# A change to a kernel

A Trainium2 kernel in Tile for eight cores. Each change is traced through the code before it is run; then its result is given, and at the end why.

## The inputs

From the reference program:

~~~python
kernel_name = 'mk_recurrent_d1_jaxref_r4_aa4fe6'
_drawn_inputs = setup_float32
def setup_float32(seed: int=0):
    np.random.seed(seed)
    _w = jnp.asarray
    def _L0_attn_setup():
        import jax, jax.numpy as jnp
        import numpy as np
        D_MODEL = 512
        N_HEADS = 16
        SEQ_LEN = 512
        BATCH = 2
        BIAS_MAX = 8.0
        def alibi_bias(n_heads, seq_len, dtype):
            pos = jnp.arange(1 - seq_len, 1, dtype=dtype)
            m = jnp.arange(1, n_heads + 1, dtype=dtype) * (BIAS_MAX / n_heads)
            slopes = 1.0 / 2.0 ** m
            return pos[None, :] * slopes[:, None]
        key = jax.random.key(0)
        k1, k2, k3 = jax.random.split(key, 3)
        s = 1.0 / np.sqrt(D_MODEL)
        x = jax.random.normal(k1, (BATCH, SEQ_LEN, D_MODEL), dtype=jnp.float32)
        Wqkv = jax.random.normal(k2, (3 * D_MODEL, D_MODEL), dtype=jnp.float32) * s
        b_qkv = jnp.zeros((3 * D_MODEL,), dtype=jnp.float32)
        Wout = jax.random.normal(k3, (D_MODEL, D_MODEL), dtype=jnp.float32) * s
        b_out = jnp.zeros((D_MODEL,), dtype=jnp.float32)
        return {'x': x, 'Wqkv': Wqkv, 'b_qkv': b_qkv, 'Wout': Wout, 'b_out': b_out}
    _L0_attn_in = _L0_attn_setup()
    def _L0_ffn_setup():
        import jax, jax.numpy as jnp
        import numpy as np
        DIM = 512
        HIDDEN = 2048
        NUM_EXPERTS = 2
        BATCH, SEQ = (4, 256)
        key = jax.random.key(0)
        k1, k2, k3, k4 = jax.random.split(key, 4)
        x = jax.random.normal(k1, (BATCH, SEQ, DIM), dtype=jnp.float32)
        w_router = jax.random.normal(k2, (NUM_EXPERTS, DIM), dtype=jnp.float32) * (1.0 / np.sqrt(DIM))
        w_fc = jax.random.normal(k3, (NUM_EXPERTS, HIDDEN, DIM), dtype=jnp.float32) * (1.0 / np.sqrt(DIM))
        w_proj = jax.random.normal(k4, (NUM_EXPERTS, DIM, HIDDEN), dtype=jnp.float32) * (1.0 / np.sqrt(HIDDEN))
        return {'x': x, 'w_router': w_router, 'w_fc': w_fc, 'w_proj': w_proj}
    _L0_ffn_in = _L0_ffn_setup()
    _d = {'L0_attn_x': _L0_attn_in['x'], 'L0_attn_Wqkv': _L0_attn_in['Wqkv'], 'L0_attn_b_qkv': _L0_attn_in['b_qkv'], 'L0_attn_Wout': _L0_attn_in['Wout'], 'L0_attn_b_out': _L0_attn_in['b_out'], 'L0_ffn_w_router': _L0_ffn_in['w_router'], 'L0_ffn_w_fc': _L0_ffn_in['w_fc'], 'L0_ffn_w_proj': _L0_ffn_in['w_proj']}
    _x0 = _d['L0_attn_x']
    _d['L0_attn_x'] = jax.random.normal(jax.random.fold_in(jax.random.key(0), 1), (8, 512, 512), dtype=_x0.dtype)
    del _x0
    return _d
def setup_float32(seed=0):
    import zlib
    import numpy as np
    out = dict(_drawn_inputs(seed))
    spreads = {'L0_attn_b_qkv': (0.0, 0.1), 'L0_attn_b_out': (0.0, 0.1)}
    factors = {}
    for name, (base, spread) in spreads.items():
        noise = np.random.default_rng([zlib.crc32(name.encode()), seed]).standard_normal(out[name].shape)
        drawn = base * np.exp(spread * noise) if base else spread * noise
        out[name] = jnp.asarray(drawn.astype(out[name].dtype))
    for name, factor in factors.items():
        out[name] = (out[name] * factor).astype(out[name].dtype)
    return out
def setup_inputs():
    return {k: jnp.asarray(v).astype(jnp.bfloat16) for k, v in setup_float32(0).items()}
~~~

## The kernel

This version passes the check below.

~~~python
import numpy as np
import concourse.bass as bass
from concourse import mybir
from concourse.kernels.custom_comms.operand import get_peer_info
from concourse.libnrt import PhysicalAddress
from concourse.replica_groups import logical_to_physical_core_id
BF = mybir.dt.bfloat16
F32 = mybir.dt.float32
F16 = mybir.dt.float16
I32 = mybir.dt.int32
ACT = mybir.ActivationFunctionType
ALU = mybir.AluOpType
AX = mybir.AxisListType
ET = mybir.EngineType
H = 16
NS = 576
def input_shard_spec():
    return {"L0_attn_x": (("core_a", "core_b", "hbm"), None, None)}
def _qwidth(h):
    return 128 if h < 2 else 256 if h < 4 else 512
def _exp_pieces():
    cols, table = {}, []
    for h in range(H):
        slope = 2.0 ** (-(h + 1) * 0.5)
        R = _qwidth(h)
        for kt in range(4):
            for a in range(0, 512, R):
                if a + R <= 128 * kt:
                    continue
                cols[h, kt, a] = len(table)
                k = 128 * kt + np.arange(128)
                table.append(slope * (k - (a + R / 2)))
    return cols, np.stack(table, 1).astype(np.float32)
EXP = {0: 0, 1: 0, 3: 1, 4: 1}
SLOT = {0: 0, 1: 128, 3: 320, 4: 448}
TBLK = {0: [0, 4], 1: [0, 1, 3, 4], 2: [0, 1, 2, 3, 4], 3: [0, 1, 2, 3, 4]}
def kernel(tc, ins, outs):
    nc = tc.nc
    x, wqkv, bqkv = ins["L0_attn_x"], ins["L0_attn_Wqkv"], ins["L0_attn_b_qkv"]
    wout, bout = ins["L0_attn_Wout"], ins["L0_attn_b_out"]
    wr, wfc, wproj = ins["L0_ffn_w_router"], ins["L0_ffn_w_fc"], ins["L0_ffn_w_proj"]
    out = outs[0]
    V, S, G, PE = nc.vector, nc.scalar, nc.gpsimd, nc.tensor
    ecols, etab = _exp_pieces()
    NE = etab.shape[1]
    p = np.arange(128)
    tok = p[:, None] + 128 * np.arange(4)[None, :]
    blk = np.stack([p, 128 + p, 256 + p % 64, 320 + p, 448 + p], 1)
    thr = np.tile(64.0 * np.arange(9)[None, :], (128, 1))
    slopes = np.tile((2.0 ** (-0.5 * np.arange(1, 17)))[None, :], (128, 1))
    f32c = np.concatenate([etab, 575.0 - tok, blk, thr, slopes, tok], 1).astype(np.float32)
    f16c = np.concatenate([np.eye(128), (p[:, None] < p[None, :])], 1).astype(np.float16)
    f32d = nc.inline_tensor(f32c, name="f32c")
    f16d = nc.inline_tensor(f16c, name="f16c")
    from contextlib import ExitStack
    with ExitStack() as st:
        cst = st.enter_context(tc.sbuf_pool(name="cst", bufs=1))
        wrk = st.enter_context(tc.sbuf_pool(name="wrk", bufs=2))
        psum = st.enter_context(tc.psum_pool(name="psum", bufs=1))
        def ps(tag, bufs, dtype=F32, shape=(128, 512)):
            return psum.tile(list(shape), dtype, name=tag, tag=tag, bufs=bufs)
        x_sb = cst.tile([128, 4, 512], BF, name="x_sb")
        for t in range(4):
            (nc.sync if t % 2 == 0 else S).dma_start(out=x_sb[:, t, :], in_=x[0, t * 128 : (t + 1) * 128, :])
        fc = cst.tile([128, f32c.shape[1]], F32, name="fc")
        hc = cst.tile([128, f16c.shape[1]], F16, name="hc")
        bqk = cst.tile([8, 128], BF, name="bqk")
        wr2 = cst.tile([2, 512], BF, name="wr2")
        brow = cst.tile([1, 1024], BF, name="brow")
        idb = cst.tile([128, 128], BF, name="idb")
        pm = cst.tile([2, 128], BF, name="pm")
        ones16 = cst.tile([128, 128], F16, name="ones16")
        onesb = cst.tile([128, 128], BF, name="onesb")
        zrow = cst.tile([128, 512], BF, name="zrow")
        sched = tc.manual_schedule(engines={ET.PE, ET.Pool, ET.SP})
        sched.__enter__()
        G.dma_start(out=wr2[:], in_=wr[:, :])
        G.dma_start(out=bqk[:], in_=bqkv[0:1024].rearrange("(t p) -> t p", p=128))
        G.memset(pm[:], 1.0)
        G.affine_select(out=pm[:], in_=pm[:], pattern=[[0, 128]], compare_op=ALU.is_ge, fill=-1.0, base=0, channel_multiplier=-1)
        G.memset(idb[:], 1.0)
        G.affine_select(out=idb[:], in_=idb[:], pattern=[[1, 128]], compare_op=ALU.is_equal, fill=0.0, base=0, channel_multiplier=-1)
        G.dma_start(out=brow[:, 0:512], in_=bqkv[1024:1536].unsqueeze(0))
        G.dma_start(out=hc[:], in_=f16d[:, :])
        G.dma_start(out=fc[:], in_=f32d[:, :])
        G.dma_start(out=brow[:, 512:1024], in_=bout[:].unsqueeze(0))
        G.memset(onesb[:], 1.0)
        G.memset(ones16[:], 1.0)
        G.memset(zrow[:], 0.0)
        keep = cst.tile([128, 1], F32, name="keep")
        G.memset(keep[:], 1.0)
        ebias = fc[:, 0:NE]
        c575 = fc[:, NE : NE + 4]
        cblk = fc[:, NE + 4 : NE + 9]
        cthr = fc[:, NE + 9 : NE + 18]
        cslope = fc[:, NE + 18 : NE + 34]
        cqpos = fc[:, NE + 34 : NE + 38]
        id16 = hc[:, 0:128]
        tri16 = hc[:, 128:256]
        epst = cst.tile([128, 1], F32, name="epst")
        V.memset(epst[:], 1e-5)
        warm = cst.tile([128, 512], BF, name="warm")
        V.memset(warm[:], 0.0)
        wact = cst.tile([128, 1], F32, name="wact")
        S.activation(out=wact[:], in_=epst[:], func=ACT.Sqrt)
        woT = cst.tile([128, 4, 512], BF, name="woT")
        wfT = cst.tile([128, 2 * 4 * 2048], BF, name="wfT")
        wpT = cst.tile([128, 2 * 16 * 512], BF, name="wpT")
        xs = cst.tile([128, 4, NS], BF, name="xs")
        qT_all = cst.tile([128, 2048], BF, name="qT")
        kT_all = cst.tile([128, 2048], BF, name="kT")
        qT = [qT_all[:, g * 512 : g * 512 + 512] for g in range(4)]
        kT = [kT_all[:, g * 512 : g * 512 + 512] for g in range(4)]
        v_sb = cst.tile([128, 4, 512], BF, name="v_sb")
        s_sb = cst.tile([128, 4, 512], BF, name="s_sb")
        ctxT_all = cst.tile([128, 2048], BF, name="ctxT")
        ctxT = [ctxT_all[:, g * 512 : g * 512 + 512] for g in range(4)]
        ppT = [cst.tile([128, 512], BF, name=f"ppT{b}") for b in range(5)]
        hw = cst.tile([128, 4], F32, name="hw")
        early = late = cst
        dpool = st.enter_context(tc.tile_pool(name="dram", bufs=1, space=bass.MemoryType.DRAM))
        xs_d = dpool.tile([NS, 512], BF, name="xs_d")
        r0 = cst.tile([128, 4096], BF, name="r0", tag="r0")
        r1 = cst.tile([128, 4096], BF, name="r1", tag="r1")
        wqT = [v.rearrange("p (k n) -> p k n", k=4) for v in (r0[:, 0:2048], r0[:, 2048:4096], r1[:, 0:2048])]
        xnTa = r1[:, 2048:4096].rearrange("p (k n) -> p k n", k=4)
        for i, a, b in ((0, 128, 256), (1, 128, 256), (2, 0, 512), (0, 256, 512), (1, 256, 512), (0, 0, 128), (1, 0, 128)):
            nc.sync.dma_start_transpose(out=wqT[i][:, :, a:b], in_=wqkv[i * 512 + a : i * 512 + b, :])
        wf4 = wfT[:].rearrange("p (e k n) -> p e k n", e=2, k=4)
        wp4 = wpT[:].rearrange("p (e j n) -> p e j n", e=2, j=16)
        def load_fc(e):
            for q in range(4):
                r = slice(q * 512, q * 512 + 512)
                nc.sync.dma_start_transpose(out=wf4[:, e, :, r], in_=wfc[e, r, :])
        def load_proj(e, qs=(0, 1, 2, 3)):
            for q in qs:
                r = slice(q * 512, q * 512 + 512)
                nc.sync.dma_start_transpose(out=wp4[:, e, q * 4 : q * 4 + 4, :], in_=wproj[e, :, r])
        load_fc(0)
        xn = early.tile([128, 4, 512], BF, name="xn")
        mv = early.tile([128, 4, 2], F32, name="mv")
        rstd = early.tile([128, 4], F32, name="rstd")
        for i in range(9):
            w = ps("av", 2)
            PE.matmul(w[:], lhsT=warm[:, 0:128], rhs=warm[:], start=True, stop=True)
        wdp = ps("s", 4)
        PE.matmul(wdp[:], lhsT=pm[:], rhs=wr2[:], start=True, stop=True)
        wd = wdp[:]
        bvb = cst.tile([128, 512], BF, name="bvb")
        bob = cst.tile([128, 512], BF, name="bob")
        bqkT = cst.tile([128, 8], F32, name="bqkT")
        def bn(t):
            st6 = wrk.tile([128, 6], F32, name="st6")
            V.bn_stats(out=st6[:], in_=x_sb[:, t, :])
            V.bn_aggr(out=mv[:, t, :], in_=st6[:])
            S.activation(out=rstd[:, t : t + 1], in_=mv[:, t, 1:2], func=ACT.Sqrt, bias=epst[:])
        tps = {}
        def norm(t):
            V.reciprocal(out=rstd[:, t : t + 1], in_=rstd[:, t : t + 1])
            V.tensor_scalar(
                out=xn[:, t, :], in0=x_sb[:, t, :], scalar1=mv[:, t, 0:1], scalar2=rstd[:, t : t + 1],
                op0=ALU.subtract, op1=ALU.mult,
            )
            tps[t] = tp = ps("hp", 2, BF)
            for k in range(4):
                PE.transpose(tp[:, k * 128 : (k + 1) * 128], xn[:, t, k * 128 : (k + 1) * 128], idb[:])
            for i in range(2):
                w = ps("av", 2)
                PE.matmul(w[:], lhsT=warm[:, 0:128], rhs=warm[:], start=True, stop=True)
        def tcopy(t):
            S.copy(out=xnTa[:, :, t * 128 : (t + 1) * 128], in_=tps[t][:].rearrange("p (k q) -> p k q", k=4))
        dl = early.tile([128, 4], F32, name="dl")
        e0 = early.tile([128, 4], F16, name="e0")
        ne0 = early.tile([128, 4], F32, name="ne0")
        sc = early.tile([128, 5], F32, name="sc")
        sci = early.tile([128, 5], I32, name="sci")
        eoi = cst.tile([128, 10], I32, name="eoi")
        sc16 = early.tile([128, 4], F16, name="sc16")
        dn = early.tile([128, 1], F32, name="dn")
        with tc.manual_schedule(engines={ET.DVE, ET.Activation}):
            bn(0)
            bn(1)
            norm(0)
            bn(2)
            tcopy(0)
            norm(1)
            bn(3)
            tcopy(1)
            norm(2)
            tcopy(2)
            norm(3)
            tcopy(3)
            for t in range(4):
                junk = wrk.tile([128, 512], F32, name="th")
                V.scalar_tensor_tensor(
                    out=junk[:], in0=x_sb[:, t, :], scalar=mv[:, t, 0:1], in1=wd[:], op0=ALU.subtract, op1=ALU.mult,
                    accum_out=dl[:, t : t + 1],
                )
            S.activation(out=wact[:], in_=rstd[:, 3:4], func=ACT.Exp)
            V.tensor_tensor(out=dl[:], in0=dl[:], in1=rstd[:], op=ALU.mult)
            V.tensor_scalar(out=e0[:], in0=dl[:], scalar1=0.0, scalar2=None, op0=ALU.is_ge)
            V.tensor_scalar(out=ne0[:], in0=dl[:], scalar1=0.0, scalar2=None, op0=ALU.is_lt)
            V.tensor_tensor(out=sc[:, 0:4], in0=ne0[:], in1=c575, op=ALU.mult)
        bps = ps("av", 2, BF)
        PE.transpose(bps[:, 0:8], bqk[:], idb[0:8, 0:8])
        V.tensor_copy(out=bqkT[:], in_=bps[:, 0:8])
        bb = ps("av", 2)
        PE.matmul(bb[:], lhsT=onesb[0:1, :], rhs=brow[:, 0:512], start=True, stop=True)
        S.copy(out=bvb[:], in_=bb[:])
        def val(t):
            a = ps("av", 2)
            for k in range(4):
                PE.matmul(a[:], lhsT=xnTa[:, k, t * 128 : (t + 1) * 128], rhs=wqT[2][:, k, :], start=k == 0, stop=k == 3)
            V.tensor_tensor(out=v_sb[:, t, :], in0=a[:], in1=bvb[:], op=ALU.add)
        def qk(g, parts=(0, 1)):
            for which in parts:
                dst = (qT, kT)[which]
                a = ps("hp", 2)
                o = g * 128
                for k in range(4):
                    PE.matmul(a[:], lhsT=wqT[which][:, k, o : o + 128], rhs=xnTa[:, k, :], start=k == 0, stop=k == 3)
                bc = bqkT[:, which * 4 + g : which * 4 + g + 1]
                V.tensor_scalar(out=dst[g], in0=a[:], scalar1=bc, scalar2=None, op0=ALU.add)
        def reload():
            with tc.If(emid == 1):
                nc.sync.dma_start(out=wfT[:, 0:8192], in_=wfT[:, 8192:16384])
                nc.sync.dma_start(out=wpT[:, 0:8192], in_=wpT[:, 8192:16384])
        scale = 32.0 ** -0.5
        fsum = cst.tile([128, 9], F32, name="fsum")
        pts = {}
        later = []
        def do_later(n):
            for f, c in later[:n]:
                f(c)
            del later[:n]
        pending = []
        def flush():
            while pending:
                pt = pending.pop()
                G.affine_select(
                    out=pt[:, :, 0:128], in_=pt[:, :, 0:128], pattern=[[0, 4], [1, 128]], compare_op=ALU.is_ge, fill=0.0,
                    base=0, channel_multiplier=-1,
                )
        def scores(g, kt):
            flush()
            q0 = 128 * kt
            pt = late.tile([128, 4, 512 - q0], BF, name=f"pt{kt}", bufs=2)
            sps = [ps("s", 4) for i in range(4)]
            for i in range(4):
                r = slice(32 * i, 32 * i + 32)
                PE.matmul(sps[i][:, q0:512], lhsT=kT[g][r, q0 : q0 + 128], rhs=qT[g][r, q0:512], start=True, stop=True)
            for i in range(4):
                h = 4 * g + i
                R = _qwidth(h)
                for a in range(0, 512, R):
                    lo, hi = max(a, q0), a + R
                    if hi <= lo:
                        continue
                    c = ecols[h, kt, a]
                    S.activation(
                        out=pt[:, i, lo - q0 : hi - q0], in_=sps[i][:, lo:hi], func=ACT.Exp, bias=ebias[:, c : c + 1], scale=scale
                    )
            pending.append(pt)
            pts[g, kt] = pt
        def av(g):
            flush()
            cp = ps("av", 2)
            dp = ps("av", 2)
            for kt in range(4):
                for i in range(4):
                    r = slice(32 * i, 32 * i + 32)
                    PE.matmul(dp[r, 128 * kt : 512], lhsT=onesb[:, 0:32], rhs=pts[g, kt][:, i, :], start=kt == 0, stop=kt == 3, tile_position=(0, 32 * i))
            for kt in range(4):
                for i in range(4):
                    h = 4 * g + i
                    r = slice(32 * i, 32 * i + 32)
                    PE.matmul(cp[r, 128 * kt : 512], lhsT=v_sb[:, kt, h * 32 : h * 32 + 32], rhs=pts[g, kt][:, i, :], start=kt == 0, stop=kt == 3, tile_position=(0, 32 * i))
            dsb = wrk.tile([128, 512], F32, name="dsb")
            csb = wrk.tile([128, 512], F32, name="csb")
            S.activation(out=dsb[:], in_=dp[:], func=ACT.Copy, accum_out=fsum[:, g : g + 1])
            S.copy(out=csb[:], in_=cp[:])
            def piece(c):
                r = slice(c * 128, c * 128 + 128)
                V.reciprocal(out=dsb[:, r], in_=dsb[:, r])
                G.tensor_tensor(out=ctxT[g][:, r], in0=csb[:, r], in1=dsb[:, r], op=ALU.mult)
            def total(c):
                junk = wrk.tile([128, 512], F32, name="csb")
                S.activation(out=junk[:], in_=dsb[:], func=ACT.Copy, accum_out=fsum[:, 4 + g : 5 + g])
            later.extend((piece, c) for c in range(4))
            later.append((total, 0))
        def exact_attention():
            iok = wrk.tile([128, 512], F32, name="th")
            G.iota(iok[:], pattern=[[1, 512]], base=0, channel_multiplier=0, allow_small_or_imprecise_dtypes=True)
            with tc.For_i(0, 4, 1) as g:
                kst = wrk.tile([128, 512], BF, name="lr", tag="lr")
                V.tensor_copy(out=kst[:], in_=kT_all[:, bass.ds(g * 512, 512)])
                vst = wrk.tile([128, 4, 128], BF, name="lm", tag="lm")
                V.tensor_copy(out=vst[:], in_=v_sb[:, :, bass.ds(g * 128, 128)])
                slp = wrk.tile([128, 4], F32, name="slp")
                V.tensor_copy(out=slp[:], in_=cslope[:, bass.ds(g * 4, 4)])
                with tc.For_i(0, 4, 1) as qt:
                    qst = wrk.tile([128, 128], BF, name="qst")
                    V.tensor_copy(out=qst[:], in_=qT_all[:, bass.ds(g * 512 + qt * 128, 128)])
                    qp = wrk.tile([128, 1], F32, name="qp")
                    V.tensor_copy(out=qp[:], in_=cqpos[:, bass.ds(qt, 1)])
                    cp = ps("av", 2)
                    for i in range(4):
                        r = slice(32 * i, 32 * i + 32)
                        sp = ps("s", 4)
                        PE.matmul(sp[:], lhsT=qst[r, :], rhs=kst[r, :], start=True, stop=True)
                        bt = wrk.tile([128, 512], F32, name="dsb")
                        V.tensor_scalar(out=bt[:], in0=iok[:], scalar1=qp[:], scalar2=-1e30, op0=ALU.is_gt, op1=ALU.mult)
                        V.scalar_tensor_tensor(out=bt[:], in0=iok[:], scalar=slp[:, i : i + 1], in1=bt[:], op0=ALU.mult, op1=ALU.add)
                        V.scalar_tensor_tensor(out=bt[:], in0=sp[:], scalar=scale, in1=bt[:], op0=ALU.mult, op1=ALU.add)
                        nm = wrk.tile([128, 1], F32, name="nm")
                        V.tensor_reduce(out=nm[:], in_=bt[:], axis=AX.X, op=ALU.max)
                        V.tensor_scalar(out=nm[:], in0=nm[:], scalar1=-1.0, scalar2=None, op0=ALU.mult)
                        den = wrk.tile([128, 1], F32, name="den")
                        S.activation(out=bt[:], in_=bt[:], func=ACT.Exp, bias=nm[:], accum_out=den[:])
                        V.reciprocal(out=den[:], in_=den[:])
                        pn = wrk.tile([128, 512], BF, name="u")
                        V.tensor_scalar(out=pn[:], in0=bt[:], scalar1=den[:], scalar2=None, op0=ALU.mult)
                        tp = ps("hp", 2, BF)
                        for kt in range(4):
                            PE.transpose(tp[:, kt * 128 : kt * 128 + 128], pn[:, kt * 128 : kt * 128 + 128], idb[:])
                        pT = wrk.tile([128, 512], BF, name="pT")
                        S.copy(out=pT[:], in_=tp[:])
                        for kt in range(4):
                            PE.matmul(
                                cp[r, 0:128], lhsT=vst[:, kt, r], rhs=pT[:, kt * 128 : kt * 128 + 128],
                                start=kt == 0, stop=kt == 3, tile_position=(0, 32 * i),
                            )
                    V.tensor_copy(out=ctxT_all[:, bass.ds(g * 512 + qt * 128, 128)], in_=cp[:, 0:128])
        def outproj(t):
            a = ps("s", 4)
            for g in range(4):
                PE.matmul(a[:], lhsT=ctxT[g][:, t * 128 : (t + 1) * 128], rhs=woT[:, g, :], start=g == 0, stop=g == 3)
            V.tensor_tensor(out=s_sb[:, t, :], in0=a[:], in1=bob[:], op=ALU.add)
            V.tensor_scalar(out=s_sb[:, t, :], in0=s_sb[:, t, :], scalar1=hw[:, t : t + 1], scalar2=None, op0=ALU.mult)
        def slots():
            rp = ps("av", 2)
            for t in range(4):
                for tt in range(t + 1):
                    PE.matmul(
                        rp[:, t : t + 1], lhsT=tri16 if tt == t else ones16[:], rhs=e0[:, tt : tt + 1], start=tt == 0, stop=tt == t
                    )
            for tt in range(4):
                PE.matmul(rp[:, 4:5], lhsT=ones16[:], rhs=e0[:, tt : tt + 1], start=tt == 0, stop=tt == 3)
            V.tensor_tensor(out=sc[:, 0:4], in0=sc[:, 0:4], in1=rp[:, 0:4], op=ALU.add)
            V.tensor_tensor(out=sc[:, 4:5], in0=cblk[:, 0:1], in1=rp[:, 4:5], op=ALU.add)
            V.tensor_copy(out=sci[:], in_=sc[:])
            eo = early.tile([128, 9], F32, name="eo")
            V.tensor_scalar(out=eo[:], in0=cthr, scalar1=rp[:, 4:5], scalar2=8192.0, op0=ALU.is_ge, op1=ALU.mult)
            V.tensor_copy(out=eoi[:, 0:9], in_=eo[:])
            V.tensor_scalar(out=eoi[:, 9:10], in0=cthr[:, 4:5], scalar1=rp[:, 4:5], scalar2=None, op0=ALU.is_ge)
            V.tensor_scalar(out=dn[:], in0=rp[:, 4:5], scalar1=256.0, scalar2=None, op0=ALU.subtract)
            V.tensor_tensor(out=dn[:], in0=dn[:], in1=dn[:], op=ALU.mult)
            V.tensor_scalar(out=fsum[:, 8:9], in0=dn[:], scalar1=4096.5, scalar2=1e30, op0=ALU.is_gt, op1=ALU.mult)
            V.tensor_copy(out=sc16[:], in_=sc[:, 0:4])
            scat = []
            for t in range(5):
                scat.append(G.indirect_dma_start(
                    out=xs_d[:, :], out_offset=bass.IndirectOffsetOnAxis(ap=sci[0 : 128 if t < 4 else 64, t : t + 1], axis=0),
                    in_=xn[:, t, :] if t < 4 else zrow[0:64, :], in_offset=None,
                ))
            for i in range(5):
                for j in range(i):
                    tc.declare_no_dep(scat[i].ins, scat[j].ins, reason="every slot is written once")
        with tc.manual_schedule(engines={ET.DVE}):
            qk(1, (0,))
            slots()
            qk(1, (1,))
        val(0)
        scores(1, 0)
        val(1)
        val(2)
        scores(1, 1)
        qk(2)
        scores(1, 2)
        val(3)
        scores(1, 3)
        qk(3)
        scores(2, 0)
        qk(0)
        av(1)
        scores(2, 1)
        load_proj(0, (0,))
        nc.sync.dma_start_transpose(out=xs[:, :, :], in_=xs_d[:, :])
        load_proj(0, (1, 2, 3))
        load_fc(1)
        load_proj(1)
        nc.sync.dma_start_transpose(out=woT[:, :, :], in_=wout[:, :])
        emid = nc.values_load(
            eoi[0:1, 9:10], engines=[ET.SP], min_val=0, max_val=1, skip_runtime_bounds_check_because="a comparison result",
        )
        scb = early.tile([128, 4, 128], F16, name="scb")
        G.tensor_copy(out=scb[:], in_=sc16[:].unsqueeze(2).to_broadcast([128, 4, 128]))
        def unpermuter():
            ab = early.tile([128, 4], F32, name="ab")
            V.tensor_scalar(out=ab[:], in0=dl[:], scalar1=-1.0, scalar2=None, op0=ALU.mult)
            V.tensor_tensor(out=ab[:], in0=ab[:], in1=dl[:], op=ALU.min)
            S.activation(out=ab[:], in_=ab[:], func=ACT.Exp)
            V.tensor_scalar(out=ab[:], in0=ab[:], scalar1=2.0, scalar2=2.0, op0=ALU.mult, op1=ALU.add)
            V.reciprocal(out=hw[:], in_=ab[:])
            bb = ps("av", 2)
            PE.matmul(bb[:], lhsT=onesb[0:1, :], rhs=brow[:, 512:1024], start=True, stop=True)
            S.copy(out=bob[:], in_=bb[:])
            srp = ps("av", 2)
            for t in range(4):
                PE.matmul(srp[:, t * 128 : (t + 1) * 128], lhsT=scb[:, t, :], rhs=id16, start=True, stop=True)
            srow = early.tile([128, 512], F16, name="srow")
            V.tensor_copy(out=srow[:], in_=srp[:])
            for b in range(5):
                V.tensor_scalar(out=ppT[b][:], in0=srow[:], scalar1=cblk[:, b : b + 1], scalar2=None, op0=ALU.is_equal)
        big = cst
        recv = []
        for i in range(4):
            rt = cst.tile([128, 4096 if i < 2 else 3584], BF, name=f"r{i}", tag=f"r{i}")[:, 0:3584]
            recv.append(rt.rearrange("p (r d) -> p r d", r=7) if i < 2 else rt.rearrange("p (r t d) -> p r t d", r=7, t=2))
        ysb, asb, yps = {}, {}, {}
        y_all = late.tile([128, 5 * 512], BF, name="y_all")
        for b in range(5):
            ysb[b] = y_all[:, b * 512 : b * 512 + 512]
        def fcg(b, jg):
            if jg == 0:
                asb[b] = late.tile([128, 16, 128], BF, name="a_sb", bufs=2)
            hp = ps("hp", 2)
            for jj in range(4):
                j = jg * 4 + jj
                for k in range(4):
                    PE.matmul(
                        hp[:, jj * 128 : (jj + 1) * 128], lhsT=wf4[:, EXP[b], k, j * 128 : (j + 1) * 128],
                        rhs=xs[:, k, SLOT[b] : SLOT[b] + 128], start=k == 0, stop=k == 3,
                    )
            hv = hp[:].rearrange("p (j q) -> p j q", j=4)
            lr = wrk.tile([128, 4, 128], BF, name="lr")
            lm = wrk.tile([128, 4, 128], BF, name="lm")
            if b == 3 or jg % 2:
                S.activation(out=lr[:], in_=hv, func=ACT.Abs, scale=0.5)
            else:
                V.tensor_scalar(out=lr[:], in0=hv, scalar1=0.5, scalar2=None, op0=ALU.mult)
            V.tensor_tensor(out=lm[:], in0=hv, in1=lr[:], op=ALU.max)
            G.tensor_tensor(out=asb[b][:, jg * 4 : jg * 4 + 4, :], in0=lm[:], in1=lm[:], op=ALU.mult)
            do_later(1)
        def proj(b, j0, j1):
            if j0 == 0:
                yps[b] = ps("av", 2)
            yp = yps[b]
            do_later(2)
            for j in range(j0, j1):
                PE.matmul(yp[:], lhsT=asb[b][:, j, :], rhs=wp4[:, EXP[b], j, :], start=j == 0, stop=j == 15)
            if j1 == 16:
                if b == 3:
                    V.scalar_tensor_tensor(out=ysb[b][:], in0=yp[:], scalar=keep[:], in1=zrow[:], op0=ALU.mult, op1=ALU.add)
                else:
                    V.tensor_copy(out=ysb[b][:], in_=yp[:])
        def mid_fc(m):
            hp = ps("hp", 2)
            for k in range(4):
                for q in range(2):
                    PE.matmul(
                        hp[64 * q : 64 * q + 64, :], lhsT=xs[:, k, 256:320], rhs=wf4[:, 0, k, (2 * m + q) * 512 : (2 * m + q + 1) * 512],
                        start=k == 0, stop=k == 3, tile_position=(0, 64 * q),
                    )
            lr = wrk.tile([128, 512], BF, name="lr")
            lm = wrk.tile([128, 512], BF, name="lm")
            S.activation(out=lr[:], in_=hp[:], func=ACT.Abs, scale=0.5)
            V.tensor_tensor(out=lm[:], in0=hp[:], in1=lr[:], op=ALU.max)
            G.tensor_tensor(out=a2m[:, m, :], in0=lm[:], in1=lm[:], op=ALU.mult)
        def mid_turn():
            tp = ps("hp", 2, BF, (128, 1024))
            for m in range(2):
                for c in range(4):
                    o = (m * 4 + c) * 128
                    PE.transpose(tp[:, o : o + 128], a2m[:, m, c * 128 : c * 128 + 128], idb[:])
            S.copy(out=atm, in_=tp[:])
        a2m = xn[:, 0:2, :]
        atm = xn[:, 2:4, :].rearrange("p a b -> p (a b)")
        def mid_proj(c0, c1):
            yp = ps("av", 2)
            for n in range(8):
                m, c = divmod(n, 4)
                for q in range(2):
                    PE.matmul(
                        yp[64 * q : 64 * q + 64, 0 : c1 - c0], lhsT=atm[:, n * 128 + q * 64 : n * 128 + q * 64 + 64],
                        rhs=wp4[:, 0, (2 * m + q) * 4 + c, c0:c1], start=n == 0, stop=n == 7, tile_position=(0, 64 * q),
                    )
            if c0 == 256:
                S.copy(out=ysb[2][:, c0:c1], in_=yp[:, 0 : c1 - c0])
            else:
                V.tensor_copy(out=ysb[2][:, c0:c1], in_=yp[:, 0 : c1 - c0])
        def exact_experts():
            with tc.For_i(0, 16, 1) as j:
                for proj_w in (False, True):
                    wn = wrk.tile([128, 4, 128], BF, name="lm")
                    if proj_w:
                        src = wproj[0, :, bass.ds(j * 128, 128)].rearrange("(c p) n -> p c n", p=128)
                    else:
                        src = wfc[0, bass.ds(j * 128, 128), :].rearrange("p (c n) -> p c n", c=4)
                    nc.sync.dma_start(out=wn[:], in_=src)
                    tp = ps("hp", 2, BF)
                    for c in range(4):
                        PE.transpose(tp[:, c * 128 : c * 128 + 128], wn[:, c, :], idb[:])
                    if proj_w:
                        S.copy(out=wpT[:, bass.ds(j * 512, 512)], in_=tp[:])
                    else:
                        S.copy(out=wf4[:, 0, :, bass.ds(j * 128, 128)], in_=tp[:].rearrange("p (c n) -> p c n", c=4))
            with tc.For_i(0, 2, 1) as u, tc.For_i(0, 2, 1) as v:
                ycs = bass.ds(u * 1536 + v * 512, 512)
                V.memset(y_all[:, ycs], 0.0)
                for w in range(2):
                    eh = wrk.tile([128, 1], I32, name="eh")
                    V.tensor_copy(out=eh[:], in_=eoi[:, bass.ds(u * 5 + v * 2 + w, 1)])
                    eo = nc.values_load(
                        eh[0:1, 0:1], engines=[ET.PE], min_val=0, max_val=8192,
                        skip_runtime_bounds_check_because="a comparison result times 8192",
                    )
                    xh = wrk.tile([128, 4, 64], BF, name="u")
                    V.tensor_copy(out=xh[:], in_=xs[:, :, bass.ds(u * 320 + v * 128 + w * 64, 64)])
                    a = late.tile([128, 16, 128], BF, name="a_sb", bufs=2)
                    G.memset(a[:], 0.0)
                    with tc.For_i(0, 16, 1) as j:
                        hp = ps("hp", 2)
                        hv = hp[:, 0:64]
                        for k in range(4):
                            PE.matmul(hv, lhsT=wfT[:, bass.ds(eo + (j * 128 + k * 2048), 128)], rhs=xh[:, k, :], start=k == 0, stop=k == 3)
                        lr = wrk.tile([128, 64], BF, name="lr")
                        lm = wrk.tile([128, 64], BF, name="lm")
                        S.activation(out=lr[:], in_=hv, func=ACT.Abs, scale=0.5)
                        V.tensor_tensor(out=lm[:], in0=hv, in1=lr[:], op=ALU.max)
                        af = a[:].rearrange("p j q -> p (j q)")
                        G.tensor_tensor(out=af[:, bass.ds(j * 128 + w * 64, 64)], in0=lm[:], in1=lm[:], op=ALU.mult)
                    yf = ps("av", 2)
                    for j in range(16):
                        PE.matmul(yf[:], lhsT=a[:, j, :], rhs=wpT[:, bass.ds(eo + j * 512, 512)], start=j == 0, stop=j == 15)
                    V.tensor_tensor(out=y_all[:, ycs], in0=yf[:], in1=y_all[:, ycs], op=ALU.add)
            eo = nc.values_load(
                eoi[0:1, 4:5], engines=[ET.DVE], min_val=0, max_val=8192,
                skip_runtime_bounds_check_because="a comparison result times 8192",
            )
            V.tensor_copy(out=wfT[:, 0:8192], in_=wfT[:, bass.ds(eo, 8192)])
            V.tensor_copy(out=wpT[:, 0:8192], in_=wpT[:, bass.ds(eo, 8192)])
            V.tensor_copy(out=zrow[:], in_=ysb[3])
            V.memset(keep[:], 0.0)
        ot = {}
        def gate(gp, t, c0, c1, o):
            n = c1 - c0
            th = wrk.tile([128, 512], F32, name="th")
            S.activation(out=th[:, 0:n], in_=gp[:, c0:c1], func=ACT.Tanh, scale=hw[:, t : t + 1])
            u = wrk.tile([128, 512], BF, name="u")
            V.scalar_tensor_tensor(out=u[:, 0:n], in0=th[:, 0:n], scalar=1.0, in1=gp[:, c0:c1], op0=ALU.add, op1=ALU.mult)
            V.tensor_tensor(out=u[:, 0:n], in0=u[:, 0:n], in1=s_sb[:, t, c0:c1], op=ALU.mult)
            V.tensor_tensor(out=o, in0=u[:, 0:n], in1=x_sb[:, t, c0:c1], op=ALU.add)
        def unperm(gp, t, blocks, first, last, c0=0, c1=512):
            for n, b in enumerate(blocks):
                PE.matmul(
                    gp[:, c0:c1], lhsT=ppT[b][:, t * 128 : (t + 1) * 128], rhs=ysb[b][:, c0:c1],
                    start=first and n == 0, stop=last and n == len(blocks) - 1,
                )
        def combine(t):
            gp = ps("s", 4)
            unperm(gp, t, TBLK[t], True, True)
            ot[t] = late.tile([128, 512], BF, name=f"o{t}")
            gate(gp, t, 0, 512, ot[t][:])
        dsched = tc.manual_schedule(engines={ET.DVE})
        dsched.__enter__()
        fcg(0, 0)
        scores(2, 2)
        fcg(0, 1)
        scores(2, 3)
        fcg(0, 2)
        scores(3, 0)
        av(2)
        fcg(0, 3)
        scores(3, 1)
        proj(0, 0, 8)
        scores(3, 2)
        proj(0, 8, 16)
        scores(3, 3)
        fcg(1, 0)
        scores(0, 0)
        av(3)
        fcg(1, 1)
        scores(0, 1)
        fcg(1, 2)
        scores(0, 2)
        fcg(1, 3)
        scores(0, 3)
        proj(1, 0, 8)
        flush()
        proj(1, 8, 16)
        reload()
        fcg(4, 0)
        av(0)
        fcg(4, 1)
        unpermuter()
        pid = nc.sync.partition_id()
        with tc.collective(replica_groups=[list(range(8))], shared_outs=recv, sems=4) as cc:
            def send(i):
                for arm in tc.SwitchCoreId([ET.Pool], n=128):
                    rank = arm.logical % 8
                    base = arm.logical - rank
                    if rank == 0:
                        total = 0
                        for r in range(1, 8):
                            src = PhysicalAddress.from_phys(logical_to_physical_core_id(base + r, arm.node_id_4), node_id=arm.node_id_4)
                            total += bin(get_peer_info(src, arm.pa).peer_dma_mask).count("1")
                        cc.wait_entry_barrier(synchronizes=[recv[i]])
                        cc.wait_inc(cc.sems[i], total, acquire=[recv[i]])
                    else:
                        dst = PhysicalAddress.from_phys(logical_to_physical_core_id(base, arm.node_id_4), node_id=arm.node_id_4)
                        pi = get_peer_info(arm.pa, dst)
                        cc.remote_dma(
                            recv[i][:, rank - 1], ot[i][:], remote_sem=cc.sems[i], pid=pi.peer_pid,
                            routing_id=pi.peer_routing_id, dma_engine_mask=pi.peer_dma_mask,
                        )
            def store(i):
                with tc.If(pid == 0):
                    if i < 2:
                        ts = slice(i * 128, (i + 1) * 128)
                        nc.sync.dma_start(out=out[0, ts, :], in_=ot[i][:])
                        nc.sync.dma_start(out=out[1:8, ts, :].rearrange("r p d -> p r d"), in_=recv[i])
                    else:
                        cs = slice(256 * (i - 2), 256 * (i - 1))
                        nc.sync.dma_start(out=out[0, 256:512, cs].rearrange("(t p) d -> p t d", p=128), in_=ot[i][:])
                        for t in (2, 3):
                            nc.sync.dma_start(out=out[1:8, t * 128 : t * 128 + 128, cs].rearrange("r p d -> p r d"), in_=recv[i][:, :, t - 2, :])
            fcg(4, 2)
            fcg(4, 3)
            proj(4, 0, 8)
            do_later(len(later))
            fok = cst.tile([128, 9], F32, name="fok")
            fcnt = cst.tile([128, 1], F32, name="fcnt")
            V.tensor_scalar(out=fok[:], in0=fsum[:], scalar1=1e25, scalar2=0.0, op0=ALU.is_lt, op1=ALU.add, accum_out=fcnt[:])
            fc16 = cst.tile([128, 2], F16, name="fc16")
            V.tensor_copy(out=fc16[:, 0:1], in_=fcnt[:])
            V.tensor_tensor(out=fc16[:, 1:2], in0=fcnt[:], in1=fok[:, 8:9], op=ALU.subtract)
            fp = ps("s", 4)
            PE.matmul(fp[:, 0:2], lhsT=ones16[:], rhs=fc16[:], start=True, stop=True)
            flag = cst.tile([128, 2], I32, name="flag")
            V.tensor_copy(out=flag[:], in_=fp[:, 0:2])
            proj(4, 8, 16)
            good = nc.values_load(
                flag[0:1, 0:1], min_val=0, max_val=1152, skip_runtime_bounds_check_because="a count of at most 1152",
            )
            with tc.If(good < 1152):
                exact_experts()
                sane = nc.values_load(
                    flag[0:1, 1:2], min_val=0, max_val=1024, skip_runtime_bounds_check_because="a count of at most 1024",
                )
                with tc.If(sane < 1024):
                    exact_attention()
            outproj(0)
            outproj(1)
            combine(0)
            fcg(3, 0)
            outproj(2)
            send(0)
            fcg(3, 1)
            outproj(3)
            store(0)
            fcg(3, 2)
            fcg(3, 3)
            mid_fc(0)
            mid_fc(1)
            proj(3, 0, 8)
            mid_turn()
            proj(3, 8, 16)
            combine(1)
            send(1)
            gp = {(t, c0): ps("s", 4) for c0 in (0, 256) for t in (2, 3)}
            for c0 in (0, 256):
                for t in (2, 3):
                    unperm(gp[t, c0], t, (0, 1, 4, 3), True, False, c0, c0 + 256)
            store(1)
            for i, c0, c1 in ((2, 0, 256), (3, 256, 512)):
                ot[i] = late.tile([128, 2, 256], BF, name=f"o{i}")
            def last(i, c0, c1):
                u = wrk.tile([128, 2, 256], BF, name="u")
                for t in (2, 3):
                    unperm(gp[t, c0], t, (2,), False, True, c0, c1)
                ths = []
                for t in (2, 3):
                    th = wrk.tile([128, 256], F32, name="th")
                    S.activation(out=th[:], in_=gp[t, c0][:, c0:c1], func=ACT.Tanh, scale=hw[:, t : t + 1])
                    ths.append(th)
                for t in (2, 3):
                    V.scalar_tensor_tensor(
                        out=u[:, t - 2, :], in0=ths[t - 2][:], scalar=1.0, in1=gp[t, c0][:, c0:c1], op0=ALU.add, op1=ALU.mult
                    )
                V.tensor_tensor(out=u[:], in0=u[:], in1=s_sb[:, 2:4, c0:c1], op=ALU.mult)
                V.tensor_tensor(out=ot[i][:], in0=u[:], in1=x_sb[:, 2:4, c0:c1], op=ALU.add)
            mid_proj(0, 256)
            mid_proj(256, 512)
            last(2, 0, 256)
            send(2)
            last(3, 256, 512)
            send(3)
            store(2)
            store(3)
        dsched.__exit__(None, None, None)
        sched.__exit__(None, None, None)
~~~

## The check

Each version is built for the chip and then run in the instruction-level simulator with its race detector on. The run must end, and the outputs must be finite and agree with the reference within bounds. A version can fail by a data race, a semaphore race, a deadlock, NaN or inf, wrong values, a read of memory that it has not written, or a refusal by the build. The simulator fills memory that was never written with NaN and refuses most reads of bytes that still belong to an earlier tile. Tile gives a tile its slot at its first write; tiles of one tag take their slots in the order in which the code first writes them, while other ready work may be reordered; a deadlock over slots is found when the kernel is built.

## Change 1, to the kernel above

~~~diff
--- before.py
+++ after.py
@@ -435,7 +435,7 @@
             hv = hp[:].rearrange("p (j q) -> p j q", j=4)
             lr = wrk.tile([128, 4, 128], BF, name="lr")
             lm = wrk.tile([128, 4, 128], BF, name="lm")
-            if b == 3 or jg % 2:
+            if b in (3, 4) or jg % 2:
                 S.activation(out=lr[:], in_=hv, func=ACT.Abs, scale=0.5)
             else:
                 V.tensor_scalar(out=lr[:], in0=hv, scalar1=0.5, scalar2=None, op0=ALU.mult)
@@ -517,8 +517,8 @@
                     )
                     xh = wrk.tile([128, 4, 64], BF, name="u")
                     V.tensor_copy(out=xh[:], in_=xs[:, :, bass.ds(u * 320 + v * 128 + w * 64, 64)])
-                    a = late.tile([128, 16, 128], BF, name="a_sb", bufs=2)
-                    G.memset(a[:], 0.0)
+                    af = late.tile([128, 4, 512], BF, name="pt0", bufs=2).rearrange("p a n -> p (a n)")
+                    G.memset(af, 0.0)
                     with tc.For_i(0, 16, 1) as j:
                         hp = ps("hp", 2)
                         hv = hp[:, 0:64]
@@ -528,11 +528,10 @@
                         lm = wrk.tile([128, 64], BF, name="lm")
                         S.activation(out=lr[:], in_=hv, func=ACT.Abs, scale=0.5)
                         V.tensor_tensor(out=lm[:], in0=hv, in1=lr[:], op=ALU.max)
-                        af = a[:].rearrange("p j q -> p (j q)")
                         G.tensor_tensor(out=af[:, bass.ds(j * 128 + w * 64, 64)], in0=lm[:], in1=lm[:], op=ALU.mult)
                     yf = ps("av", 2)
                     for j in range(16):
-                        PE.matmul(yf[:], lhsT=a[:, j, :], rhs=wpT[:, bass.ds(eo + j * 512, 512)], start=j == 0, stop=j == 15)
+                        PE.matmul(yf[:], lhsT=af[:, j * 128 : j * 128 + 128], rhs=wpT[:, bass.ds(eo + j * 512, 512)], start=j == 0, stop=j == 15)
                     V.tensor_tensor(out=y_all[:, ycs], in0=yf[:], in1=y_all[:, ycs], op=ALU.add)
             eo = nc.values_load(
                 eoi[0:1, 4:5], engines=[ET.DVE], min_val=0, max_val=8192,
@@ -570,17 +569,18 @@
         scores(2, 3)
         fcg(0, 2)
         scores(3, 0)
-        av(2)
         fcg(0, 3)
         scores(3, 1)
+        av(2)
         proj(0, 0, 8)
         scores(3, 2)
         proj(0, 8, 16)
         scores(3, 3)
+        unpermuter()
         fcg(1, 0)
         scores(0, 0)
+        fcg(1, 1)
         av(3)
-        fcg(1, 1)
         scores(0, 1)
         fcg(1, 2)
         scores(0, 2)
@@ -591,9 +591,8 @@
         proj(1, 8, 16)
         reload()
         fcg(4, 0)
+        fcg(4, 1)
         av(0)
-        fcg(4, 1)
-        unpermuter()
         pid = nc.sync.partition_id()
         with tc.collective(replica_groups=[list(range(8))], shared_outs=recv, sems=4) as cc:
             def send(i):
@@ -627,7 +626,10 @@
                             nc.sync.dma_start(out=out[1:8, t * 128 : t * 128 + 128, cs].rearrange("r p d -> p r d"), in_=recv[i][:, :, t - 2, :])
             fcg(4, 2)
             fcg(4, 3)
-            proj(4, 0, 8)
+            proj(4, 0, 16)
+            fcg(3, 0)
+            fcg(3, 1)
+            fcg(3, 2)
             do_later(len(later))
             fok = cst.tile([128, 9], F32, name="fok")
             fcnt = cst.tile([128, 1], F32, name="fcnt")
@@ -639,7 +641,7 @@
             PE.matmul(fp[:, 0:2], lhsT=ones16[:], rhs=fc16[:], start=True, stop=True)
             flag = cst.tile([128, 2], I32, name="flag")
             V.tensor_copy(out=flag[:], in_=fp[:, 0:2])
-            proj(4, 8, 16)
+            fcg(3, 3)
             good = nc.values_load(
                 flag[0:1, 0:1], min_val=0, max_val=1152, skip_runtime_bounds_check_because="a count of at most 1152",
             )
@@ -653,14 +655,10 @@
             outproj(0)
             outproj(1)
             combine(0)
-            fcg(3, 0)
             outproj(2)
             send(0)
-            fcg(3, 1)
             outproj(3)
             store(0)
-            fcg(3, 2)
-            fcg(3, 3)
             mid_fc(0)
             mid_fc(1)
             proj(3, 0, 8)
~~~

### Trace

1. Hunks in order.
 - `fcg`: block 4's `lr` always comes from ScalarE `Abs`.
 - `exact_experts`: tile `a` (tag `a_sb`) becomes `af`, a flattened `[128, 4, 512]` tile of tag `pt0`. The per-j `af` line goes, and the matmul slices `af`.
 - Schedule: `av(2)` moves behind `fcg(0, 3)` and `scores(3, 1)`; `unpermuter()` moves before `fcg(1, 0)`; `av(3)` moves behind `fcg(1, 1)`; `av(0)` moves behind `fcg(4, 1)`.
 - `proj(4)` becomes one call. `fcg(3, 0..3)` moves before the `If(good < 1152)`. Tags touched include `a_sb`, `lr`, `lm`, `hp`, `av`, `csb`, `dsb`, `pt*`.

2. Does `Abs` change block 4's values? For h<0, max(h, |h|/2) = |h|/2, where the old form gave h/2. The next line squares `lm`, so both give h²/4. For h>0 both give h. ScalarE may read PSUM and writes bf16 to SBUF. Equal.

3. Is the new `af` legal? Its size is 4·512 = 2048 bf16, equal to 16·128, and to `pt0` in `scores(g, 0)`, where 512 − q0 = 512. Space does not grow. Column j·128 + w·64 matches the earlier flattening, and the slice `j * 128 : j * 128 + 128` equals `a[:, j, :]`. `G.memset(af, 0.0)` writes everything before the PE reads. `rearrange` is called on the tile without `[:]`; tensors offer that method in the language, and the grouping is contiguous.

4. Does `pt0` have a free slot there? First writes run g = 1, 2, 3, 0. The last readers are `av(3)` and `av(0)`, both before the `If`. Two slots serve the two tiles w = 0, 1. The old tag would have collided, because `asb[3]` is now live across the `If`; the change of tag removes that.

5. `pt` slots with later `av`. At `scores(3, 1)`, g = 2 and g = 3 hold two slots each of `pt0` and `pt1`, and g = 1 was released by `av(1)`. `av(2)` comes before `scores(3, 2)` and `scores(0, 0)`. At `scores(0, 0)`, g = 3 and g = 0 hold `pt0`; `av(3)` precedes `scores(0, 1)`. Never three live. `flush()` inside `av(1)`, `av(2)` and `av(3)` masks the pending tile before it is read by its own later `av`.

6. `later` and the two-slot tags `dsb`, `csb`, by hand. After `av(1)`: five entries. `fcg(0, 0..3)` takes the four pieces, leaving total 1. `av(2)` makes six. `proj(0, 0, 8)` takes total 1 and piece 0; `proj(0, 8, 16)` takes pieces 1 and 2; `fcg(1, 0)` piece 3; `fcg(1, 1)` total 2.
 `av(3)` then finds the list empty, so `dsb` of g = 1 is released. `fcg(1, 2)`, `fcg(1, 3)` and the two `proj(1)` calls take all five. `av(0)` starts empty again; `fcg(4, 2)`, `fcg(4, 3)`, `proj(4, 0, 16)` take four, and `fcg(3, 0)` the total. `csb` first writes: csb1, csb2, junk1, junk2, csb3; junk1 reuses csb1 after its piece 3. No cycle.

7. `unpermuter` earlier: are its inputs written? `dl` and `sc16` come from earlier DVE work, `scb` from `G.tensor_copy` ahead of `fcg(0, 0)`, `brow` and `id16` from early DMAs. Its `bb` and `srp` take `av` slots; `yps[0]` was evacuated by the `V.tensor_copy` in `proj(0, 8, 16)`, earlier on DVE. `hw`, `bob` and `ppT` are written once, and are read only from `outproj` on.

8. PSUM banks: 4 + 2 + 2 = 8, unchanged. `av(2)`, `av(3)`, `av(0)` each fall where no `yps` is open, since `proj(0)`, `proj(1)` and `proj(4)` bracket none of them. The `fp` tile uses `s` after the last scores.

9. `fcg(3)` before the `If`. It reads expert 1's `wf4` and `xs` at 320..447; `reload` only reads expert 1. `asb[3]` takes the slot of `asb[1]`, read out by `proj(1, 8, 16)`. Does the fallback spoil `asb[3]`? It writes the first halves of `wfT` and `wpT`, `y_all`, `zrow`, `keep`, and `pt0`. `proj(3)` then multiplies by `keep` = 0 and adds `zrow`, as designed.

10. `fsum` is complete before `fok`: the totals are drained by `do_later(len(later))`. The Pool squares of `fcg(3)` now precede `send(0)`, so core 0's `cc.wait_inc` no longer stands before them. Senders depend on nothing from core 0's later work, so no cross-core cycle arises. `mid_fc` still follows `send(0)`.

11. No fault was found. The riskiest access is `asb[3]` held across the `If` beside the fallback's buffer; `name="pt0", bufs=2` closes it, since all attention readers precede it. The small residual risk is the unbracketed `rearrange`. The forecast is a pass.

Verdict before the run: it passes the check (chance of passing: 88 in 100).

### Result

The version passed the check.

## Why change 1 passed

A near version deadlocked:

~~~text
concourse.bass_interp.DeadlockException: Deadlock detected!
Tile a_sb_1386 (needed by I-1325, BassTileConditionalBlock from kernel.py::649) is waiting for a slot of tag 'a_sb' (without tag= or offset=, a tile's tag is its name) of pool 'cst' (bufs=2); only 1 of that tag's slots is held (by a_sb_1217), but this control-flow block can't start until as many are free as its body uses.
If the tiles on a line above must be live at the same time, raise bufs= for their tag or give some of them another tag.
Core 0, ins I-1631, InstMatmult from kernel.py::337 deadlocked waiting for instruction I-1629, InstTensorCopy from kernel.py::333 to complete in instruction I-1631
[cut]
~~~

From that version to this one:

~~~diff
--- before.py
+++ after.py
@@ -518,6 +518,6 @@
                     xh = wrk.tile([128, 4, 64], BF, name="u")
                     V.tensor_copy(out=xh[:], in_=xs[:, :, bass.ds(u * 320 + v * 128 + w * 64, 64)])
-                    a = late.tile([128, 16, 128], BF, name="a_sb", bufs=2)
-                    G.memset(a[:], 0.0)
+                    af = late.tile([128, 4, 512], BF, name="pt0", bufs=2).rearrange("p a n -> p (a n)")
+                    G.memset(af, 0.0)
                     with tc.For_i(0, 16, 1) as j:
                         hp = ps("hp", 2)
@@ -529,9 +529,8 @@
                         S.activation(out=lr[:], in_=hv, func=ACT.Abs, scale=0.5)
                         V.tensor_tensor(out=lm[:], in0=hv, in1=lr[:], op=ALU.max)
-                        af = a[:].rearrange("p j q -> p (j q)")
                         G.tensor_tensor(out=af[:, bass.ds(j * 128 + w * 64, 64)], in0=lm[:], in1=lm[:], op=ALU.mult)
                     yf = ps("av", 2)
                     for j in range(16):
-                        PE.matmul(yf[:], lhsT=a[:, j, :], rhs=wpT[:, bass.ds(eo + j * 512, 512)], start=j == 0, stop=j == 15)
+                        PE.matmul(yf[:], lhsT=af[:, j * 128 : j * 128 + 128], rhs=wpT[:, bass.ds(eo + j * 512, 512)], start=j == 0, stop=j == 15)
                     V.tensor_tensor(out=y_all[:, ycs], in0=yf[:], in1=y_all[:, ycs], op=ALU.add)
             eo = nc.values_load(
~~~

The edit moves `fcg(3, 0)` to `fcg(3, 3)` ahead of `with tc.If(good < 1152)`, while `proj(3, 0, 8)` and `proj(3, 8, 16)` stay behind it. `asb[3]` therefore holds one of the two `a_sb` slots across the block.

The near version's body still took `a_sb` tiles, one for each trip of `for w in range(2)`. Its message gives the rule: the block cannot start until as many slots are free as its body uses. One slot was held by `a_sb_1217`, likely `asb[3]`. Its release waits for `proj(3)`, which lies behind the block.

The line `af = late.tile([128, 4, 512], BF, name="pt0", bufs=2)` avoids this. Both `pt0` slots are free there: the last holders are the tiles of g = 3 and g = 0, read by `av(3)` and `av(0)` before the `If`. The tile has the same 2048 elements per partition, and `af[:, j * 128 : j * 128 + 128]` selects what `a[:, j, :]` did.

In the starting kernel `fcg(3, 0)` followed the block and `proj(4, 8, 16)` preceded it, so no `a_sb` tile was live across it. The deadlock was found at build, so nothing reached a chip.

The trace in hindsight. The forecast was right. Steps 4 and 9 decided it: `asb[3]` lives across the `If`, and the change of tag removes the collision.

Step 10 is false twice. "core 0's cc.wait_inc no longer stands before them": `cc.wait_inc` only declares a count and by default holds no engine, and `fcg(3, 0)` already preceded `send(0)`. "the totals are drained by do_later(len(later))": `fcg(3, 0)` takes the last total, so the list is empty there, as step 6 counted.

Step 9's list of what the fallback "writes" omits `ctxT_all` and work tiles such as `lr`, `lm` and `u`; none is `asb[3]`.

The pass settles the doubt over `rearrange` without `[:]`. It does not show that the fallback arms executed.

To carry over. When a tile's producer moves ahead of a Tile conditional block and its consumer stays behind, count the slots of that tag that other tiles first written inside the block use as well, since the block starts only when as many are free as those tiles use. A body that borrows another tag and uses all of its slots, as here with `pt0`, needs the last readers of the tiles that hold them ahead of the block.
